# Expert-weight prefetch on the sync engine: separate release conditions for the two weight buffers of a slot

A Trainium2 kernel in raw Bass, reviewed for correctness before it was run.

## The reference

~~~python
import numpy as np
import jax
import jax.numpy as jnp
def _softmax(x, axis=-1):
    return jax.nn.softmax(x, axis=axis)
def _gelu(x):
    return jax.nn.gelu(x, approximate=True)
def _silu(x):
    return jax.nn.silu(x)
def _sigmoid(x):
    return jax.nn.sigmoid(x)
def _layernorm(x, axis=-1, eps=1e-05):
    m = jnp.mean(x, axis=axis, keepdims=True)
    v = jnp.var(x, axis=axis, keepdims=True)
    return (x - m) / jnp.sqrt(v + eps)
def _scatter_add(tgt, idx, src, axis=0):
    return tgt.at[idx].add(src)
def _segment_sum(src, seg, n):
    return jax.ops.segment_sum(src, seg, n)
kernel_name = 'mk_lm_tower_d1_tok_ids768_r4_19dda6'
def setup_inputs(seed: int=0):
    np.random.seed(seed)
    _w = jnp.asarray
    def _rec_inputs():
        import jax
        import jax.numpy as jnp
        _rk = jax.random.key(seed)
        x = jax.random.randint(jax.random.fold_in(_rk, 1), (8, 256), 0, 12565, jnp.int32)
        return x
    x = _rec_inputs()
    def _L0_tok_setup():
        import jax, jax.numpy as jnp
        import numpy as np
        VOCAB, RANK, D_MODEL = (12565, 64, 192)
        B, S = (8, 1024)
        key = jax.random.key(seed)
        k_ids, k_emb, k_proj = jax.random.split(key, 3)
        input_ids = jax.random.randint(k_ids, (B, S), 0, VOCAB)
        embed_table = jax.random.normal(k_emb, (VOCAB, RANK), dtype=jnp.float32) * 0.02
        proj_up = jax.random.normal(k_proj, (D_MODEL, RANK), dtype=jnp.float32) * 0.02
        return {'input_ids': input_ids, 'embed_table': embed_table, 'proj_up': proj_up}
    _L0_tok_all = _L0_tok_setup()
    _L0_tok_in = {k: v for k, v in _L0_tok_all.items() if k in ('embed_table', 'proj_up')}
    del _L0_tok_all
    def _L0_attn_setup():
        import jax, jax.numpy as jnp
        import numpy as np
        import math
        B, S, D = (4, 1024, 192)
        key = jax.random.key(seed)
        ks = jax.random.split(key, 7)
        sc = 0.02
        return {'x': jax.random.normal(ks[0], (B, S, D), dtype=jnp.float32), 'Wq': jax.random.normal(ks[1], (D, D), dtype=jnp.float32) * sc, 'bq': jax.random.normal(ks[2], (D,), dtype=jnp.float32) * sc, 'Wk': jax.random.normal(ks[3], (D, D), dtype=jnp.float32) * sc, 'bk': jax.random.normal(ks[4], (D,), dtype=jnp.float32) * sc, 'Wv': jax.random.normal(ks[5], (D, D), dtype=jnp.float32) * sc, 'bv': jax.random.normal(ks[6], (D,), dtype=jnp.float32) * sc}
    _L0_attn_all = _L0_attn_setup()
    _L0_attn_in = {k: v for k, v in _L0_attn_all.items() if k in ('Wq', 'bq', 'Wk', 'bk', 'Wv', 'bv')}
    del _L0_attn_all
    def _L0_ffn_setup():
        import jax, jax.numpy as jnp
        import numpy as np
        D = 192
        H = 768
        G = 4
        E = 4
        KG = 2
        KE = 1
        EPS = 1e-05
        key = jax.random.key(seed)
        ks = jax.random.split(key, 12)
        s = 0.02
        x = jax.random.normal(ks[0], (2, 256, D), dtype=jnp.float32)
        Wg = jax.random.normal(ks[1], (D, G), dtype=jnp.float32) * s
        bg = jnp.zeros((G,), jnp.float32)
        We = jax.random.normal(ks[2], (G, D, E), dtype=jnp.float32) * s
        be = jnp.zeros((G, E), jnp.float32)
        W1 = jax.random.normal(ks[3], (G, E, D, H), dtype=jnp.float32) * s
        b1 = jnp.zeros((G, E, H), jnp.float32)
        W2 = jax.random.normal(ks[4], (G, E, H, D), dtype=jnp.float32) * s
        b2 = jnp.zeros((G, E, D), jnp.float32)
        Wp = jax.random.normal(ks[5], (D, D), dtype=jnp.float32) * s
        bp = jnp.zeros((D,), jnp.float32)
        gamma = jnp.ones((D,), jnp.float32)
        beta = jnp.zeros((D,), jnp.float32)
        return {'x': x, 'Wg': Wg, 'bg': bg, 'We': We, 'be': be, 'W1': W1, 'b1': b1, 'W2': W2, 'b2': b2, 'Wp': Wp, 'bp': bp, 'gamma': gamma, 'beta': beta}
    _L0_ffn_all = _L0_ffn_setup()
    _L0_ffn_in = {k: v for k, v in _L0_ffn_all.items() if k in ('Wg', 'bg', 'We', 'be', 'W1', 'b1', 'W2', 'b2', 'Wp', 'bp', 'gamma', 'beta')}
    del _L0_ffn_all
    return {'x': x, 'L0_tok_embed_table': _L0_tok_in['embed_table'], 'L0_tok_proj_up': _L0_tok_in['proj_up'], 'L0_attn_Wq': _L0_attn_in['Wq'], 'L0_attn_bq': _L0_attn_in['bq'], 'L0_attn_Wk': _L0_attn_in['Wk'], 'L0_attn_bk': _L0_attn_in['bk'], 'L0_attn_Wv': _L0_attn_in['Wv'], 'L0_attn_bv': _L0_attn_in['bv'], 'L0_ffn_Wg': _L0_ffn_in['Wg'], 'L0_ffn_bg': _L0_ffn_in['bg'], 'L0_ffn_We': _L0_ffn_in['We'], 'L0_ffn_be': _L0_ffn_in['be'], 'L0_ffn_W1': _L0_ffn_in['W1'], 'L0_ffn_b1': _L0_ffn_in['b1'], 'L0_ffn_W2': _L0_ffn_in['W2'], 'L0_ffn_b2': _L0_ffn_in['b2'], 'L0_ffn_Wp': _L0_ffn_in['Wp'], 'L0_ffn_bp': _L0_ffn_in['bp'], 'L0_ffn_gamma': _L0_ffn_in['gamma'], 'L0_ffn_beta': _L0_ffn_in['beta']}
def reference(x, L0_tok_embed_table, L0_tok_proj_up, L0_attn_Wq, L0_attn_bq, L0_attn_Wk, L0_attn_bk, L0_attn_Wv, L0_attn_bv, L0_ffn_Wg, L0_ffn_bg, L0_ffn_We, L0_ffn_be, L0_ffn_W1, L0_ffn_b1, L0_ffn_W2, L0_ffn_b2, L0_ffn_Wp, L0_ffn_bp, L0_ffn_gamma, L0_ffn_beta):
    import jax
    import jax.numpy as jnp
    def _L0_tok_ref(input_ids, embed_table, proj_up):
        import jax, jax.numpy as jnp
        import numpy as np
        VOCAB, RANK, D_MODEL = (12565, 64, 192)
        B, S = (8, 1024)
        low = embed_table[input_ids]
        return jnp.einsum('bsr,dr->bsd', low, proj_up)
    def _L0_attn_ref(x, Wq, bq, Wk, bk, Wv, bv):
        import jax, jax.numpy as jnp
        import numpy as np
        import math
        B, S, D = (4, 1024, 192)
        q = jnp.einsum('bsd,ed->bse', x, Wq) + bq
        k = jnp.einsum('bsd,ed->bse', x, Wk) + bk
        v = jnp.einsum('bsd,ed->bse', x, Wv) + bv
        scale = 1.0 / math.sqrt(x.shape[-1])
        scores = jnp.einsum('bsd,btd->bst', q, k) * scale
        return jnp.einsum('bst,btd->bsd', scores, v)
    def _L0_ffn_ref(x, Wg, bg, We, be, W1, b1, W2, b2, Wp, bp, gamma, beta):
        import jax, jax.numpy as jnp
        import numpy as np
        D = 192
        H = 768
        G = 4
        E = 4
        KG = 2
        KE = 1
        EPS = 1e-05
        pg = jax.nn.softmax(jnp.einsum('bsd,dg->bsg', x, Wg) + bg, axis=-1)
        gw, gi = jax.lax.top_k(pg, KG)
        pe = jax.nn.softmax(jnp.einsum('bsd,gde->bsge', x, We) + be, axis=-1)
        ew, ei = jax.lax.top_k(pe, KE)
        h = jax.nn.gelu(jnp.einsum('bsd,gedh->bsgeh', x, W1) + b1, approximate=False)
        oe = jnp.einsum('bsgeh,gehf->bsgef', h, W2) + b2
        sel = jnp.take_along_axis(oe, ei[..., None], axis=3)
        grp = jnp.sum(sel * ew[..., None], axis=3)
        gsel = jnp.take_along_axis(grp, gi[..., None], axis=2)
        out = jnp.sum(gsel * gw[..., None], axis=2)
        y = jnp.einsum('bsd,df->bsf', out, Wp) + bp
        mu = jnp.mean(y, axis=-1, keepdims=True)
        var = jnp.mean(jnp.square(y - mu), axis=-1, keepdims=True)
        return (y - mu) * jax.lax.rsqrt(var + EPS) * gamma + beta
    h = _L0_tok_ref(x, L0_tok_embed_table, L0_tok_proj_up)
    h = h + _L0_attn_ref(_layernorm(h, axis=-1), L0_attn_Wq, L0_attn_bq, L0_attn_Wk, L0_attn_bk, L0_attn_Wv, L0_attn_bv)
    h = h + _L0_ffn_ref(_layernorm(h, axis=-1), L0_ffn_Wg, L0_ffn_bg, L0_ffn_We, L0_ffn_be, L0_ffn_W1, L0_ffn_b1, L0_ffn_W2, L0_ffn_b2, L0_ffn_Wp, L0_ffn_bp, L0_ffn_gamma, L0_ffn_beta)
    return h
_drawn_inputs = setup_inputs
def setup_inputs(seed=0):
    import zlib
    import numpy as np
    out = dict(_drawn_inputs(seed))
    spreads = {'L0_ffn_bg': (0.0, 0.8),
     'L0_ffn_be': (0.0, 0.302),
     'L0_ffn_b1': (0.0, 0.703),
     'L0_ffn_b2': (0.0, 0.1),
     'L0_ffn_bp': (0.0, 0.1),
     'L0_ffn_gamma': (1.0, 0.2),
     'L0_ffn_beta': (0.0, 0.1)}
    factors = {}
    for name, (base, spread) in spreads.items():
        noise = np.random.default_rng([zlib.crc32(name.encode()), seed]).standard_normal(out[name].shape)
        drawn = base * np.exp(spread * noise) if base else spread * noise
        out[name] = jnp.asarray(drawn.astype(out[name].dtype))
    for name, factor in factors.items():
        out[name] = (out[name] * factor).astype(out[name].dtype)
    return out
~~~

## The kernel before

This version passed the check below.

Parts that the change does not touch are left out, as marked.

~~~python
from contextlib import ExitStack
import numpy as np
import concourse.bass as bass
from concourse import mybir
F32 = mybir.dt.float32
F16 = mybir.dt.float16
BF16 = mybir.dt.bfloat16
I32 = mybir.dt.int32
U32 = mybir.dt.uint32
ALU = mybir.AluOpType
ACT = mybir.ActivationFunctionType
AX = mybir.AxisListType
P = 128
EPS = 1e-5
def at_least(eng, sem, count):
    if isinstance(count, int) and count <= 0:
        return
    eng.wait_ge(sem, count)
def lm_tower(nc, x, table, proj, Wq, bq, Wk, bk, Wv, bv, Wg, bg, We, be, W1, b1, W2, b2, Wp, bp, gamma, beta, out):
    B, S = x.shape
    VOCAB, RANK = table.shape
    D = proj.shape[0]
    G, E = We.shape[0], We.shape[2]
    H = W1.shape[3]
    NT = B * S // P
    TOKENS = NT * P
    CB = S // P
    DR = D - P
    D1 = D + 1
    R1 = RANK + 1
    DL = D + 4 * (1 + G)
    EX = G * E
    K = 2
    HC = H // P
    C = 1 + G
    SLOTS = 4
    ROUNDS = -(-(K * TOKENS // P + EX - 1) // SLOTS)
    ST = ROUNDS * SLOTS
    STP = ST + 2 * SLOTS
    GROUP = 8
    LOAD1, LOAD2 = 48, 16
    DG = D // DR
    BUSY = 9
    LATE = 3
    EARLY = (B - LATE) * CB
    FULL = K * TOKENS // P // SLOTS
    AHEAD = (FULL + 1) * SLOTS - 1
    assert (CB, RANK, K) == (2, 64, 2) and HC * P == H and S == CB * P
    ROW = 2 * D
    HB = HC // 2
    x_rows = nc.dram_tensor("x_rows", [TOKENS, ROW], F32).ap()
    y_rows = nc.dram_tensor("y_rows", [K * TOKENS + SLOTS * P, D], F32).ap()
    with ExitStack() as ctx:
        def sb(name, shape, dt=F32):
            return ctx.enter_context(nc.sbuf_tensor(name, shape, dt))
        def sem(name):
            return ctx.enter_context(nc.semaphore(name))
# ... lines 58 to 74 left out
        PT = sb("PT", [P, CB, DL])
# ... lines 76 to 106 left out
        mv = sb("mv", [P, 3 + LATE, CB, 2])
        ve = sb("ve", [P, 3 + LATE, CB])
        sd = sb("sd", [P, 3 + LATE, CB])
        rs = sb("rs", [P, 3 + LATE, CB])
        tn = sb("tn", [P, 3 + LATE, CB])
        lg = sb("lg", [P, NT * C, 4])
        runs_known, steps_known, pos_step = (sem(n) for n in ("runs_known", "steps_known", "pos_step"))
        rows_done = sem("rows_done")
        hot_own, hot_row = sem("hot_own"), sem("hot_row")
        experts_counted, experts_mm, tokens_known = (sem(n) for n in (
            "experts_counted", "experts_mm", "tokens_known"))
        lx = sb("lx", [P, NT * C, 4])
        r4 = sb("r4", [P, NT * C])
        pr = sb("pr", [P, NT, C, 4])
        pmax = sb("pmax", [P, NT, C])
        first = sb("first", [P, NT, C, 4])
        pr_v, first_v = (a[:, :, :, :].rearrange("p i c e -> p (i c) e") for a in (pr, first))
        pmax_v = pmax[:, :, :].rearrange("p i c -> p (i c)")
        key = sb("key", [P, NT * C, 4])
        kmax = sb("kmax", [P, NT * C])
        pg2 = sb("pg2", [P, NT, G])
        second = sb("second", [P, NT, G])
        gmax2 = sb("gmax2", [P, NT])
        sel = sb("sel", [P, K, NT, EX])
        both = sb("both", [P, NT, EX], BF16)
        wg_ = sb("wg_", [P, NT, G])
        wk = sb("wk", [P, K, NT])
        upto = sb("upto", [P, EX, NT])
        count_i = sb("count_i", [P, 2, EX], I32)
        tiles_e = sb("tiles_e", [P, EX])
        end_e = sb("end_e", [P, EX])
        unit = sb("unit", [P, EX])
        base_e = sb("base_e", [P, EX])
        run_i = sb("run_i", [P, 2, SLOTS - 1], I32)
        run = sb("run", [P, SLOTS - 1])
        run_end = sb("run_end", [P, SLOTS - 1])
        run_step = sb("run_step", [P, SLOTS - 1])
        skipped = sb("skipped", [P, SLOTS - 1])
        tile_of = sb("tile_of", [P, 1])
        beyond = sb("beyond", [P, SLOTS - 1, K * NT])
        moved = sb("moved", [P, K * NT])
        slot_h = sb("slot_h", [P, K * NT], F16)
        step_h = sb("step_h", [P, K * NT], F16)
        rows_h = sb("rows_h", [P, K * NT], F16)
        past = sb("past", [P, EX])
        expert_f = sb("expert_f", [P, 1])
        expert = sb("expert", [1, STP], I32)
        tiles_used = sb("tiles_used", [1, 1], I32)
        steps_loaded = sb("steps_loaded", [1, 1], I32)
        place = sb("place", [P, NT, EX])
        placed = sb("placed", [P, K, NT, EX])
        slot_f = sb("slot_f", [P, K * NT])
        slot_i = sb("slot_i", [P, K * NT], I32)
        slot_t = sb("slot_t", [P, 2, K * NT], I32)
        slot_p = sb("slot_p", [P, 2, K * NT])
        inv = sb("inv", [P, 4, ST])
        token_of = sb("token_of", [P, STP], I32)
        dest_of = sb("dest_of", [P, ST], I32)
        mixw = sb("mixw", [P, NT, D + EX + 1])
        wsel = sb("wsel", [P, NT, EX])
        xg = [sb(f"xg{u}", [P, ROW]) for u in range(SLOTS)]
        xs = [sb(f"xs{u}", [P, DG, P]) for u in range(2)]
        W1_s = [sb(f"W1_s{u}", [P, DG, H // 2]) for u in range(SLOTS)]
        b1_s = [sb(f"b1_s{u}", [P, HC]) for u in range(SLOTS)]
        W2_s = [sb(f"W2_s{u}", [P, HC, D]) for u in range(SLOTS)]
        hT = [sb(f"hT{u}", [P, H]) for u in range(2)]
        yo = [sb(f"yo{u}", [P, D]) for u in range(SLOTS)]
        ys = sb("ys", [P, K, NT, D])
        room = ys[:, 0, :, :].rearrange("p i d -> p (i d)").bitcast(F16)
        hot_lane = room[:, 0:K * NT * P].rearrange("p (m l) -> p m l", l=P)
        hot_tile = room[:, K * NT * P:K * NT * (P + ST)].rearrange("p (m t) -> p m t", t=ST)
        stats_w = sb("stats_w", [P, 2, 8])
        ss3, ve3, sd3_s, rs3, tn3 = (sb(n, [P, NT]) for n in ("ss3", "ve3", "sd3_s", "rs3", "tn3"))
        mixT_m = sb("mixT_m", [P, 2, P])
        mixT_r = sb("mixT_r", [DR + EX + 1, 2, P])
        idle = sb("idle", [P, 8])
        warm = sb("warm", [P, P])
        fin = ys[:, 0, :, :]
        pA = [ctx.enter_context(nc.psum_tensor(f"pA{u}", [P, 1024], F32)) for u in range(2)]
        pX = [ctx.enter_context(nc.psum_tensor(f"pX{u}", [P, 512], F32)) for u in range(2)]
        pY = [ctx.enter_context(nc.psum_tensor(f"pY{u}", [P, 512], F32)) for u in range(2)]
        def units(v, j):
            return pA[v][:, 512 * (j // HB) + j % HB * P:512 * (j // HB) + (j % HB + 1) * P]
        ps_low = pX[1][:, 0:P]
        ps_hc = pA[0][:, 512:512 + CB * D].rearrange("p (c d) -> p c d", c=CB)
        ps_lT = pA[1][0:R1, 0:CB * P]
        ps_g = pX[0][0:R1, 0:R1]
        ps_v = pX[0][0:R1, P:P + DL]
        ps_b = pY[0][0:R1, 0:DL]
        ps_o = pY[1][:, 0:CB * DL].rearrange("p (c d) -> p c d", c=CB)
        ps_pr = pA[1][:, 0:D]
        ps_mean = pA[1][0:D // 2, 512:512 + RANK]
        ps_w = [ps[0:D // 2, 0:2 * D].rearrange("p (b n) -> p b n", b=2) for ps in (pX[0], pY[0], pY[1])]
        ps_m2 = pY[1][0:RANK, 0:D]
        ps_vkqc = pY[0][0:D // 2, 0:6 * RANK].rearrange("p (m a r) -> p m a r", m=3, a=2)
        ps_gmean = pA[1][0:D // 2, 512 + P:512 + P + 4 * C]
        ps_M2g, ps_PTg = pA[1][0:R1, 512 + 2 * P:512 + 2 * P + 4 * C], pA[1][:, 512 + 3 * P:512 + 3 * P + 4 * C]
        ps_m1 = pY[1][0:R1, 0:R1]
        ps_2m, ps_2r = pY[0][:, D:D + EX], pY[0][0:DR, D + EX:D + 2 * EX]
        ps_2p = pY[1][0:EX, 0:D]
        ps_rank = pX[0][:, 0:NT * EX].rearrange("p (i e) -> p i e", e=EX)
        ps_tot = pX[1][:, 0:NT * EX].rearrange("p (e i) -> p e i", e=EX)
        ps_inv = pY[0][:, 0:ST]
        ps_expert_row = pY[1][0:1, 0:P]
        ps_experts = pY[1][0:1, 0:STP]
        def ps_y(i):
            banks = [pY[0], pY[1], pA[0][:, 0:512], pA[0][:, 512:1024], pA[1][:, 0:512], pA[1][:, 512:1024]]
            return banks[i // 2 % 6][:, i % 2 * D:(i % 2 + 1) * D]
        GROUPS = [(0, 4), (4, 8), (8, 12), (12, 14), (14, 16)]
        ROOT_AT = {hi + 4: (g, lo, hi) for g, (lo, hi) in enumerate(GROUPS)}
        ids_in = sem("ids_in")
        gathered = [sem(f"gathered{b}") for b in range(B)]
        proj_in, vkq_in, gate_in, tail_in, b2_in, b2p_in = (sem(n) for n in (
            "proj_in", "vkq_in", "gate_in", "tail_in", "b2_in", "b2p_in"))
        consts, idle_set, warm_set = sem("consts"), sem("idle_set"), sem("warm_set")
        dve_done = sem("dve_done")
        masks = sem("masks")
        zeros, PT_done = sem("zeros"), sem("PT_done")
        projT_mm, projT_ev, mean_mm, PcT_done, Pc_done = (sem(n) for n in (
            "projT_mm", "projT_ev", "mean_mm", "PcT_done", "Pc_done"))
        vkqT_mm, vkqT_ev, M2_mm, M2_ev, kq_mm, kq_ev, M1_mm, M1_ev, kq_bias = (sem(n) for n in (
            "vkqT_mm", "vkqT_ev", "M2_mm", "M2_ev", "kq_mm", "kq_ev", "M1_mm", "M1_ev", "kq_bias"))
        b2T_mm, b2T_ev, b2p_mm, b2p_ev = (sem(n) for n in ("b2T_mm", "b2T_ev", "b2p_mm", "b2p_ev"))
        low_mm, low_ev = sem("low_mm"), sem("low_ev")
        h_mm, h_read, l_done = sem("h_mm"), sem("h_read"), sem("l_done")
        var12, sd12 = sem("var12"), sem("sd12")
        lT_mm, lT_ev = sem("lT_mm"), sem("lT_ev")
        gram_mm, gram_ev = sem("gram_mm"), sem("gram_ev")
        gv_mm, gv_ev = sem("gv_mm"), sem("gv_ev")
        bb_mm, bb_ev = sem("bb_mm"), sem("bb_ev")
        att_mm, h2_ev, x2_done = sem("att_mm"), sem("h2_ev"), sem("x2_done")
        x2_out = sem("x2_out")
        norm2 = sem("norm2")
        gate_b_in, gmean_mm, gates_done, gates_mm = (sem(n) for n in ("gate_b_in", "gmean_mm", "gates_done", "gates_mm"))
        lg_ready, lg_exp = sem("lg_ready"), sem("lg_exp")
        picked, counted = sem("picked"), sem("counted")
        hot, inv_mm, routed, pool_done, slots_known, ends_known, experts_known, proj_twice = (sem(n) for n in (
            "hot", "inv_mm", "routed", "pool_done", "slots_known", "ends_known", "experts_known", "proj_twice"))
        resid = sem("resid")
        pool_passed = sem("pool_passed")
        tok_in = [sem(f"tok_in{u}") for u in range(SLOTS)]
        w1_in = [sem(f"w1_in{u}") for u in range(SLOTS)]
        w2_in = [sem(f"w2_in{u}") for u in range(SLOTS)]
        sent = [sem(f"sent{u}") for u in range(SLOTS)]
        xs_mm, xs_ev, up_mm, gelu_done, down_mm, y_ev = (sem(n) for n in (
            "xs_mm", "xs_ev", "up_mm", "gelu_done", "down_mm", "y_ev"))
        moe_done, y_half, pe_passed = sem("moe_done"), sem("y_half"), sem("pe_passed")
        ys_in = [sem(f"ys_in{b}") for b in range(B)]
        y1w, mix_done, mixT_mm, mixT_ev, proj_mm, fin_done, fin_out = (sem(n) for n in (
            "y1w", "mix_done", "mixT_mm", "mixT_ev", "proj_mm", "fin_done", "fin_out"))
        var3, sd3, squared, z_done, centred = (sem(n) for n in ("var3", "sd3", "squared", "z_done", "centred"))
        W1_e = W1.rearrange("g e d h -> (g e) d h")
        b1_e = b1.rearrange("g e h -> (g e) h")
        W2_e = W2.rearrange("g e (j p) d -> (g e) p j d", p=P)
        x_store = x_rows.rearrange("(p i) d -> p i d", i=NT)
        y_load = y_rows[0:K * TOKENS, :].rearrange("(k p i) d -> k p i d", k=K, i=NT)
        out_b = out.rearrange("b (p c) d -> b p c d", c=CB)
        STEPS = B + 3
        def stage(s, off):
            return 0 <= s - off < B
        def norms(s):
            return slice(0, 2 if stage(s, 3) else 1) if s < B else slice(3, 3 + LATE)
        def tiles_in_use(eng):
            eng.wait_ge(experts_known, 1)
            return eng.value_load(tiles_used[0:1, 0:1], min_val=FULL * SLOTS, max_val=ST)
        block = ctx.enter_context(nc.Block())
        @block.sync
        def _(sp):
            with nc.allow_non_contiguous_dma(reason="small weights and ids"):
                sp.dma_start(ids[:, :].rearrange("p (b c) -> p b c", c=CB),
                             x.rearrange("b (p c) -> p b c", c=CB)).then_inc(ids_in, 16)
                sp.dma_start(proj_s[:, :, 0, :], proj.rearrange("(p a) r -> p a r", a=2)).then_inc(proj_in, 16)
                for n, (w, b) in enumerate(((Wv, bv), (Wk, bk), (Wq, bq))):
                    sp.dma_start(vkq[:, n, :, 0:D], w.rearrange("(p a) d -> p a d", a=2)).then_inc(vkq_in, 16)
                for n, b in enumerate((bv, bk, bq)):
                    sp.dma_start(vkq[:, n, :, D:D1], b.rearrange("(p a o) -> p a o", a=2, o=1)).then_inc(vkq_in, 16)
                sp.wait_ge(zeros, 1)
                sp.dma_start(M2[RANK:R1, 0:D], bv.rearrange("(a d) -> a d", a=1)).then_inc(vkq_in, 16)
                we = We.rearrange("g d e -> d g e")
                sp.dma_start(gates[:, :, 0, :], Wg.rearrange("(p a) e -> p a e", a=2)).then_inc(gate_in, 16)
                for a in range(2):
                    sp.dma_start(gates[:, a, 1:C, :], we.rearrange("(p a) g e -> a p g e", a=2)[a]).then_inc(gate_in, 16)
                sp.dma_start(gate_b[:, 0, :], bg.partition_broadcast(P)).then_inc(gate_b_in, 16)
                sp.dma_start(gate_b[:, 1:C, :], be.partition_broadcast(P)).then_inc(gate_b_in, 16)
                sp.dma_start(b2_s[:, :], b2.rearrange("g e d -> (g e) d")).then_inc(b2_in, 16)
                sp.dma_start(Wp_m[:, :], Wp[0:P, :]).then_inc(b2_in, 16)
                sp.dma_start(Wp_r[0:DR, :], Wp[P:D, :]).then_inc(b2_in, 16)
                sp.dma_start(Wp_r[DR + EX:DR + EX + 1, :], bp.rearrange("(a d) -> a d", a=1)).then_inc(tail_in, 16)
                sp.dma_start(gam[:, :], gamma.partition_broadcast(P)).then_inc(tail_in, 16)
                sp.dma_start(bet[:, :], beta.partition_broadcast(P)).then_inc(tail_in, 16)
            for b in range(B):
                sp.wait_ge(x2_done, b + 1)
                rows = slice(CB * b, CB * b + CB)
                for twin in range(2):
                    sp.dma_start(x_store[:, rows, :].rearrange("p i (g n f) -> p i g n f", g=DG, n=2)[:, :, :, twin, :],
                                 x2[:, rows, :].rearrange("p i (g f) -> p i g f", g=DG)).then_inc(x2_out, 16)
            sp.wait_ge(b2p_ev, 1)
            sp.dma_start(Wp_r[DR:DR + EX, :], b2p[:, :]).then_inc(b2p_in, 16)
            sp.wait_ge(experts_known, 1)
            sp.wait_ge(runs_known, 1)
            def load(t, u):
                e = sp.value_load(expert[0:1, bass.ds(t, 1)], min_val=0, max_val=EX - 1)
                for n in range(2):
                    sp.dma_start(W1_s[u][n * DR:(n + 1) * DR, :, :], W1_e[bass.ds(e, 1), :, n * H // 2:(n + 1) * H // 2].rearrange(
                        "a (g f) h -> (a f) g h", g=DG)).then_inc(w1_in[u], 16)
                with nc.allow_non_contiguous_dma(reason="one expert's bias in columns"):
                    sp.dma_start(b1_s[u][:, :], b1_e[bass.ds(e, 1), :].rearrange("a (j p) -> p (a j)", p=P)).then_inc(w1_in[u], 16)
                sp.dma_start(W2_s[u][:, :, :], W2_e[bass.ds(e, 1)].rearrange("a p j d -> (a p) j d")).then_inc(w2_in[u], 16)
            for t in range(SLOTS):
                if t == SLOTS - 2:
                    sp.wait_ge(pool_passed, 2)
                load(t, t)
            def renew(t, v):
                new = sp.value_load(expert[0:1, bass.ds(t, 1)], min_val=0, max_val=EX - 1)
                old = sp.value_load(expert[0:1, bass.ds(t - SLOTS, 1)], min_val=0, max_val=EX - 1)
                with sp.If(new != old):
                    load(t, v)
                with sp.Else():
                    sp.sem_inc(w1_in[v], LOAD1)
                    sp.sem_inc(w2_in[v], LOAD2)
            def body(t, u):
                sp.wait_ge(down_mm, t)
                renew(t + SLOTS - 1, (u + SLOTS - 1) % SLOTS)
            for u in range(1, SLOTS):
                body(u, u)
            with sp.Fori(1, FULL) as i:
                for u in range(SLOTS):
                    body(i * SLOTS + u, u)
            used = tiles_in_use(sp)
            with sp.Fori(FULL, ROUNDS) as i:
                for u in range(SLOTS):
                    v = (u + SLOTS - 1) % SLOTS
                    with sp.If(used > i * SLOTS + u + SLOTS - 1):
                        sp.wait_ge(down_mm, i * SLOTS + u)
                        renew(i * SLOTS + u + SLOTS - 1, v)
            loaded = sp.value_load(steps_loaded[0:1, 0:1], min_val=AHEAD, max_val=ST)
            for u in range(SLOTS):
                sp.wait_ge(w1_in[u], (loaded + (SLOTS - 1 - u)) // SLOTS * LOAD1)
            for u in range(SLOTS):
                sp.wait_ge(sent[u], (used + (SLOTS - 1 - u)) // SLOTS * 16)
            sp.sem_inc(moe_done, 1)
            for b in range(B):
                sp.dma_start(ys[:, :, CB * b:CB * b + CB, :].rearrange("p k i d -> p k (i d)"),
                             y_load[:, :, CB * b:CB * b + CB, :].rearrange("k p i d -> p k (i d)")).then_inc(ys_in[b], 16)
            for b in range(B):
                sp.wait_ge(fin_done, b + 1)
                sp.dma_start(out_b[b], fin[:, CB * b:CB * b + CB, :]).then_inc(fin_out, 16)
            sp.wait_ge(fin_out, 16 * B)
        @block.gpsimd
        def _(pool):
            iota = dict(allow_small_or_imprecise_dtypes=True)
            pool.iota(diff[:, :], [[1, P]], base=0, channel_multiplier=-1, **iota).then_inc(consts, 1)
            pool.iota(step_i[:, 0:1], [[0, 1]], base=0, channel_multiplier=1).then_inc(consts, 1)
            pool.wait_ge(ids_in, 16)
            for i in range(NT):
                pool.indirect_dma_start(emb[:, i, :], None, table, bass.IndirectOffsetOnAxis(
                    ap=ids[:, i:i + 1].bitcast(U32), axis=0)).then_inc(gathered[i // CB], 16)
            pool.iota(lane[:, :], [[1, P]], base=0, channel_multiplier=0, **iota).then_inc(consts, 1)
            pool.iota(rank4[:, :], [[-1, G]], base=G, channel_multiplier=0, **iota).then_inc(consts, 1)
            pool.iota(fill[:, :], [[-1, SLOTS - 1]], base=SLOTS - 1, channel_multiplier=0, **iota).then_inc(consts, 1)
            pool.iota(row_id[:, 0, :], [[1, NT]], base=1, channel_multiplier=NT, **iota).then_inc(consts, 1)
            pool.iota(row_id[:, 1, :], [[-1, NT]], base=-1, channel_multiplier=-NT, **iota).then_inc(consts, 1)
            pool.iota(dump[:, :, :], [[0, ROUNDS], [P, SLOTS]], base=K * TOKENS, channel_multiplier=1, **iota).then_inc(consts, 1)
            pool.memset(token_of[:, ST:STP], 0).then_inc(consts, 1)
            for i in range(NT):
                if i % CB == 0:
                    pool.wait_ge(norm2, i // CB + 1)
                ins = pool.tensor_scalar(x2[:, i, 0:D], h2[:, i, :], mu2[:, i:i + 1], rs2[:, i:i + 1], ALU.subtract, ALU.mult)
                if i % CB == CB - 1:
                    ins.then_inc(x2_done, 1)
            pool.wait_ge(ends_known, 1)
            pool.wait_ge(masks, 3)
            pool.wait_ge(runs_known, 1)
            steps = [0]
            def linked(ins):
                steps[0] += 1
                ins.then_inc(pool_done, 1)
                pool.wait_ge(pool_done, steps[0])
            linked(pool.tensor_tensor(skipped[:, :], later[:, :], run[:, :], ALU.mult))
            into = step_f[:, 0:1]
            for k in range(SLOTS - 1):
                linked(pool.tensor_tensor(tile_of[:, :], into, skipped[:, k:k + 1], ALU.add))
                into = tile_of[:, :]
            linked(pool.tensor_tensor(past[:, :], tile_of[:, :].to_broadcast([P, EX]), end_e[:, :], ALU.subtract))
            linked(pool.tensor_scalar(past[:, :], past[:, :], 0.0, None, ALU.is_ge))
            width = EX // 2
            while width:
                into = past[:, 0:width] if width > 1 else expert_f[:, :]
                linked(pool.tensor_tensor(into, past[:, 0:width], past[:, width:2 * width], ALU.add))
                width //= 2
            pool.tensor_scalar(expert_f[:, :], expert_f[:, :], float(EX - 1), None, ALU.min).then_inc(experts_counted, 1)
            pool.tensor_copy(rows_h[:, :], row_id[:, :, :].rearrange("p k i -> p (k i)")).then_inc(rows_done, 1)
            pool.wait_ge(rows_done, 1)
            for q in range(K * NT // GROUP):
                ms = slice(q * GROUP, (q + 1) * GROUP)
                pool.wait_ge(hot_own, q + 1)
                pool.tensor_tensor(hot_tile[:, ms, :], hot_tile[:, ms, :],
                                   rows_h[:, ms].unsqueeze(2).to_broadcast([P, GROUP, ST]), ALU.mult).then_inc(hot_row, 1)
            pool.wait_ge(tokens_known, 1)
            pool.wait_ge(x2_out, 32 * B)
            def gather(t):
                u = t % SLOTS
                at_least(pool, xs_mm, t - SLOTS + 1)
                pool.indirect_dma_start(xg[u][:, :], None, x_rows, bass.IndirectOffsetOnAxis(
                    ap=token_of[:, t:t + 1].bitcast(U32), axis=0)).then_inc(tok_in[u], 16)
            def scatter(t):
                u = t % SLOTS
                pool.wait_ge(y_ev, t + 1)
                pool.indirect_dma_start(y_rows, bass.IndirectOffsetOnAxis(
                    ap=dest_of[:, t:t + 1].bitcast(U32), axis=0), yo[u][:, :], None).then_inc(sent[u], 16)
            for t in range(SLOTS):
                gather(t)
                pool.sem_inc(pool_passed, 1)
            pool.wait_ge(tail_in, 48)
            pool.wait_ge(x2_done, B)
            pool.tensor_tensor(h2[:, :, :], h2[:, :, :], bet[:, :].unsqueeze(1).to_broadcast([P, NT, D]),
                               ALU.add).then_inc(resid, 1)
            pool.wait_ge(routed, 1)
            used = tiles_in_use(pool)
            loaded = pool.value_load(steps_loaded[0:1, 0:1], min_val=AHEAD, max_val=ST)
            gather(SLOTS)
            gather(SLOTS + 1)
            for t in range(ST):
                ahead = t + SLOTS + 2
                if ahead < FULL * SLOTS + 2:
                    gather(ahead)
                elif ahead < ST + 2:
                    with pool.If(used > ahead - 2):
                        gather(ahead)
                if t < FULL * SLOTS:
                    scatter(t)
                else:
                    with pool.If(used > t):
                        scatter(t)
            for u in range(SLOTS):
                pool.wait_ge(w2_in[u], (loaded + (SLOTS - 1 - u)) // SLOTS * LOAD2)
                pool.wait_ge(tok_in[u], (used + (SLOTS + 1 - u)) // SLOTS * 16)
        @block.scalar
        def _(act):
            def copy(dst, src, s=None):
                ins = nc.scalar.activation(dst, src, ACT.Copy)
                if s is not None:
                    ins.then_inc(s, 1)
            loads = [0]
            def load_table(function):
                loads[0] += 1
                nc.scalar.activation(idle[:, loads[0]:loads[0] + 1], idle[:, 0:1], function)
            def exponentials(lo, hi):
                act.wait_ge(lg_ready, 1 if lo == 0 else 2)
                nc.scalar.activation(lg[:, C * lo:C * hi, :], lx[:, C * lo:C * hi, :], ACT.Exp).then_inc(lg_exp, 1)
            act.wait_ge(projT_mm, 1)
            act.wait_ge(zeros, 1)
            copy(projT[:, :].rearrange("q (p a) -> q a p", a=2), ps_pr.rearrange("q (a p) -> q a p", a=2), projT_ev)
            act.wait_ge(projT_ev, 1)
            for c in range(CB):
                rows = slice(c * RANK, (c + 1) * RANK)
                copy(PT[rows, c, 0:D], projT[rows, :], PT_done)
            act.wait_ge(idle_set, 1)
            load_table(ACT.Sqrt)
            def low_turned(b):
                act.wait_ge(low_mm, b + 1)
                copy(lowT[:, b, :], ps_low, low_ev)
            def roots(s, count):
                act.wait_ge(var12, count)
                nc.scalar.activation(sd[:, norms(s), :], ve[:, norms(s), :], ACT.Sqrt).then_inc(sd12, 1)
            low_turned(0)
            for s in range(STEPS):
                if s == 0:
                    for m in range(3):
                        act.wait_ge(vkqT_mm, m + 1)
                        copy(vkqT[:, m, :, :], ps_w[m], vkqT_ev)
                if stage(s, 2):
                    b = s - 2
                    act.wait_ge(gram_mm, b + 1)
                    at_least(act, gv_mm, b - 1)
                    copy(gram[0:R1, b % 2, :], ps_g, gram_ev)
                    act.wait_ge(lT_mm, b + 1)
                    at_least(act, att_mm, b - 1)
                    copy(lT[0:R1, b % 2, :], ps_lT, lT_ev)
                if stage(s, 0) and s > 0:
                    low_turned(s)
                if s == B + 1:
                    exponentials(0, EARLY)
                if stage(s, 3):
                    b = s - 3
                    act.wait_ge(att_mm, b + 1)
                    copy(h2[:, CB * b:CB * b + CB, :], ps_o[:, :, 0:D])
                    copy(raw[:, CB * b:CB * b + CB, :], ps_o[:, :, D:DL], h2_ev)
                if stage(s, 2):
                    b = s - 2
                    act.wait_ge(gv_mm, b + 1)
                    at_least(act, bb_mm, b - 1)
                    copy(gv[0:R1, b % 2, :], ps_v, gv_ev)
                    act.wait_ge(bb_mm, b + 1)
                    at_least(act, att_mm, b - 1)
                    copy(bb[0:R1, b % 2, :], ps_b, bb_ev)
                if s < B:
                    roots(s, s + 1)
                if s == 1:
                    act.wait_ge(M2_mm, 1)
                    copy(M2[0:RANK, 0:D].rearrange("q (p a) -> q a p", a=2), ps_m2.rearrange("q (a p) -> q a p", a=2), M2_ev)
                    act.wait_ge(kq_mm, 1)
                    copy(vkqc[:, :, :, 0:RANK], ps_vkqc, kq_ev)
                    act.wait_ge(M1_mm, 1)
                    nc.scalar.activation(M1T[0:R1, :], ps_m1, ACT.Copy, scale=float(D) ** -0.5).then_inc(M1_ev, 1)
                    act.wait_ge(gates_mm, 1)
                    copy(M2[0:R1, D:DL], ps_M2g, M2_ev)
                    for c in range(CB):
                        rows = slice(c * RANK, (c + 1) * RANK)
                        copy(PT[rows, c, D:DL], ps_PTg[rows, :], PT_done)
                if s == B:
                    load_table(ACT.Exp)
                if s == B + 1:
                    load_table(ACT.Sqrt)
            roots(B + 2, B + 1)
            load_table(ACT.Exp)
            act.wait_ge(b2T_mm, 1)
            copy(b2T_m[:, :], ps_2m)
            copy(b2T_r[:, :], ps_2r, b2T_ev)
            exponentials(EARLY, NT)
            load_table(ACT.Gelu)
            act.wait_ge(b2p_mm, 1)
            copy(b2p[:, :], ps_2p, b2p_ev)
            act.wait_ge(experts_mm, 1)
            copy(expert[:, :], ps_experts)
            copy(tiles_used[:, :], end_e[0:1, EX - 1:EX], experts_known)
            def body(t, u, loads):
                v = u % 2
                act.wait_ge(up_mm, t + 1)
                at_least(act, down_mm, t - 1)
                act.wait_ge(w1_in[u], loads)
                for j in range(HC):
                    ins = nc.scalar.activation(hT[v][:, j * P:(j + 1) * P], units(v, j), ACT.Gelu, bias=b1_s[u][:, j:j + 1])
                ins.then_inc(gelu_done, 1)
            for u in range(SLOTS):
                body(u, u, LOAD1)
# ... lines 543 to 574 left out
        def _(dve):
# ... lines 576 to 626 left out
            V = nc.vector
            def exponents(lo, hi, n):
                rows = slice(C * lo, C * hi)
                N = C * (hi - lo)
# ... lines 631 to 637 left out
            def probabilities(lo, hi, n):
                rows = slice(C * lo, C * hi)
                N = C * (hi - lo)
# ... lines 641 to 799 left out
            def body(t, u, i):
                v = u % 2
                turned(t + 2, v)
                dve.wait_ge(down_mm, t + 1)
                at_least(dve, sent[u], 16 * i)
                V.tensor_copy(yo[u][:, :], pY[0][:, 0:D]).then_inc(y_half, 1)
# ... lines 806 to 862 left out
        def _(pe):
# ... lines 864 to 1006 left out
            def up(t, u, loads):
                v = u % 2
                pe.wait_ge(xs_ev, t + 1)
                pe.wait_ge(w1_in[u], loads)
                at_least(pe, gelu_done, t - 1)
                pe.sem_inc(pe_passed, 1)
                for g in range(DG):
# ... lines 1014 to 1018 left out
            def down(t, u, loads):
                v = u % 2
                pe.wait_ge(w2_in[u], loads)
                pe.wait_ge(gelu_done, t + 1)
                at_least(pe, y_ev, t)
                pe.sem_inc(pe_passed, 1)
                for j in range(HC):
                    for n, rows in enumerate(half_rows):
                        mm = pe.matmul(pY[n][:, 0:D], hT[v][rows, j * P:(j + 1) * P], W2_s[u][rows, j, :],
                                       start=(j == 0), stop=(j == HC - 1))
                mm.then_inc(down_mm, 1)
            turn(0, 0, 16)
            up(0, 0, LOAD1)
# ... lines 1032 to 1068 left out
_INS = ["x", "L0_tok_embed_table", "L0_tok_proj_up", "L0_attn_Wq", "L0_attn_bq", "L0_attn_Wk", "L0_attn_bk", "L0_attn_Wv",
        "L0_attn_bv", "L0_ffn_Wg", "L0_ffn_bg", "L0_ffn_We", "L0_ffn_be", "L0_ffn_W1", "L0_ffn_b1", "L0_ffn_W2",
        "L0_ffn_b2", "L0_ffn_Wp", "L0_ffn_bp", "L0_ffn_gamma", "L0_ffn_beta"]
def kernel(**inputs):
# ... lines 1073 to 1076 left out
    for name in _INS:
        a = np.ascontiguousarray(inputs[name])
        arrays[f"in_{name}_dram"] = a
        args.append(nc.dram_tensor(f"in_{name}_dram", a.shape, mybir.dt.from_np(a.dtype), kind="ExternalInput").ap())
    shape = (*inputs["x"].shape, inputs["L0_tok_proj_up"].shape[0])
    out = nc.dram_tensor("out_0_dram", shape, F32, kind="ExternalOutput").ap()
# ... lines 1083 to 1086 left out
~~~

## The change

The expert loop keeps four slots of weights, and the sync engine refills a slot three steps ahead of its use. The first-layer weights and bias of a slot are free once that step's Gelu has finished, while the second-layer weights are free only after its down projection. The change splits the load in two, so that W1 and b1 start after `gelu_done` and W2 after `down_mm`. It also reuses the expert index already read for the comparison instead of reading it again.

~~~diff
--- before.py
+++ after.py
@@ -303,31 +303,36 @@
             sp.wait_ge(b2p_ev, 1)
             sp.dma_start(Wp_r[DR:DR + EX, :], b2p[:, :]).then_inc(b2p_in, 16)
             sp.wait_ge(experts_known, 1)
             sp.wait_ge(runs_known, 1)
-            def load(t, u):
-                e = sp.value_load(expert[0:1, bass.ds(t, 1)], min_val=0, max_val=EX - 1)
+            def load_w1(e, u):
                 for n in range(2):
                     sp.dma_start(W1_s[u][n * DR:(n + 1) * DR, :, :], W1_e[bass.ds(e, 1), :, n * H // 2:(n + 1) * H // 2].rearrange(
                         "a (g f) h -> (a f) g h", g=DG)).then_inc(w1_in[u], 16)
                 with nc.allow_non_contiguous_dma(reason="one expert's bias in columns"):
                     sp.dma_start(b1_s[u][:, :], b1_e[bass.ds(e, 1), :].rearrange("a (j p) -> p (a j)", p=P)).then_inc(w1_in[u], 16)
+            def load_w2(e, u):
                 sp.dma_start(W2_s[u][:, :, :], W2_e[bass.ds(e, 1)].rearrange("a p j d -> (a p) j d")).then_inc(w2_in[u], 16)
             for t in range(SLOTS):
                 if t == SLOTS - 2:
                     sp.wait_ge(pool_passed, 2)
-                load(t, t)
-            def renew(t, v):
+                e = sp.value_load(expert[0:1, bass.ds(t, 1)], min_val=0, max_val=EX - 1)
+                load_w1(e, t)
+                load_w2(e, t)
+            def renew(t, v, free):
                 new = sp.value_load(expert[0:1, bass.ds(t, 1)], min_val=0, max_val=EX - 1)
                 old = sp.value_load(expert[0:1, bass.ds(t - SLOTS, 1)], min_val=0, max_val=EX - 1)
+                sp.wait_ge(gelu_done, free)
                 with sp.If(new != old):
-                    load(t, v)
+                    load_w1(new, v)
+                    sp.wait_ge(down_mm, free)
+                    load_w2(new, v)
                 with sp.Else():
                     sp.sem_inc(w1_in[v], LOAD1)
+                    sp.wait_ge(down_mm, free)
                     sp.sem_inc(w2_in[v], LOAD2)
             def body(t, u):
-                sp.wait_ge(down_mm, t)
-                renew(t + SLOTS - 1, (u + SLOTS - 1) % SLOTS)
+                renew(t + SLOTS - 1, (u + SLOTS - 1) % SLOTS, t)
             for u in range(1, SLOTS):
                 body(u, u)
             with sp.Fori(1, FULL) as i:
                 for u in range(SLOTS):
@@ -336,10 +341,9 @@
             with sp.Fori(FULL, ROUNDS) as i:
                 for u in range(SLOTS):
                     v = (u + SLOTS - 1) % SLOTS
                     with sp.If(used > i * SLOTS + u + SLOTS - 1):
-                        sp.wait_ge(down_mm, i * SLOTS + u)
-                        renew(i * SLOTS + u + SLOTS - 1, v)
+                        renew(i * SLOTS + u + SLOTS - 1, v, i * SLOTS + u)
             loaded = sp.value_load(steps_loaded[0:1, 0:1], min_val=AHEAD, max_val=ST)
             for u in range(SLOTS):
                 sp.wait_ge(w1_in[u], (loaded + (SLOTS - 1 - u)) // SLOTS * LOAD1)
             for u in range(SLOTS):
~~~

## The check

The check is the build for the chip, then a run in the instruction-level simulator with its race detector on. The run must end, and the outputs must be finite and agree with the reference within bounds. The ways it can end:

A. it passes
B. a data race: two accesses to the same memory (SBUF, PSUM or DRAM) that nothing orders, a PSUM bank conflict among them
C. a semaphore race: a wait that different increments can meet, or an increment or clear that is not ordered with a wait and can change what the wait sees
D. deadlock or hang: instructions wait on each other for ever, whether the build finds the cycle, the simulator stops, or the run times out
E. NaN or inf turns up in an output or on the way
F. wrong values: finite, but they differ from the reference by more than the check allows
G. a read of memory that was never written or still holds another tile's data, or an access out of bounds
H. the build refuses the kernel: no space, an operand or instruction that the hardware rules do not allow, or a check of the builder such as low-precision accumulation
I. the chip stops the program with an error

## The review, before the run

**W1_s, the buffer now overwritten earlier.** `renew(t + SLOTS - 1, ..., t)` refills slot (t+3)%4, which step t-1 used last. The reader is PE in `up(t-1)`. ACT starts the Gelu of step t-1 only after `act.wait_ge(up_mm, t + 1)`, which is `up_mm >= t` for that step. It then reads every `units(v, j)`, so `up_mm` must already cover all the up matmuls. The Trainium skill's TensorE page says matmuls end in program order. Thus `sp.wait_ge(gelu_done, free)` with free = t orders all reads of W1_s[v] before the DMA. Example: t=1 loads step 4 into slot 0 after `gelu_done >= 1`, which means step 0's up and Gelu are over.

**b1_s.** Its only visible reader is the Gelu bias, `bias=b1_s[u][:, j:j+1]`. `ins.then_inc(gelu_done, 1)` sits on the last of the six activations of an in-order engine. PE already relies on that same increment to read all of hT, so it covers all six bias reads.

**W2_s.** It is read by `down(t-1)`. Both the load and the `sem_inc` on `w2_in` still follow `sp.wait_ge(down_mm, free)`, in each branch. The condition is the old one.

**Counts.** The If arm gives w1_in 3×16 = 48 and w2_in 16. The Else arm gives LOAD1 = 48 and LOAD2 = 16. One renewal per step is kept, so PE, ACT and the final SP and Pool waits see the same totals.

**Overlap on one semaphore.** The skill's DMA page warns about two DMAs in flight on one semaphore.
- Step t-1's waits on w1_in, `pe.wait_ge(w1_in[u], loads)` and ACT's, both come before its `gelu_done`. All earlier increments have therefore landed and both waits have passed before SP adds more.
- For w2_in, PE's wait precedes `down_mm`, as before.

**gelu_done as a new wait on SP.** The only visible producer is ACT, one increment per step, and the count only rises. PE waiting on it too is harmless, since a wait consumes nothing.

**Deadlock.** `gelu_done >= t` always precedes `down_mm >= t`. Down of step t-1 needs W2 of t-1 and hT, never W1 of t+3, so the wait between the two loads closes no cycle.

**Trips.** FULL = 2·2048/128/4 = 8. The unconditional trips reach t = 31 and wait for 31. `tiles_used` has minimum 32, so those Gelus run. They load steps up to 34, matching AHEAD = 35. Later trips load step t+3 only under `used > i * SLOTS + u + SLOTS - 1`, so step t-1 surely exists.

**Hidden reliance on the old pacing.** A wait on w1_in used to imply that `down_mm` had reached the slot's previous step.
- ACT protects hT with its own `at_least(act, down_mm, t - 1)`, a stronger bound.
- PE protects pA with `at_least(pe, gelu_done, t - 1)` and pY with `at_least(pe, y_ev, t)`.
- DVE waits on `down_mm` and `sent` directly.

None of these leans on w1_in.

**Registers and branches.** `new` is loaded before the If and used inside it. The first use of `free` is the Gelu wait outside the If, so any computed value dominates both arms. `expert` is written once and SP has waited for `experts_known`, so reading it before the slot wait is safe. There is one value_load fewer than before in the loading arm. Waits on a register inside an If already existed in the last loop.

**Startup, shapes, numerics.** The first four loads keep their order around `pool_passed`. The DMA shapes, the experts chosen and all arithmetic are the same, and the skip test still compares with the slot's previous step.

**Least trust.** The early W1 overwrite deserves it, because part of `up` and the ACT loop around `body` are not shown. A second reader of W1_s or a second increment of `gelu_done` there would break the argument, but PE's own waits on `gelu_done` need exactly one increment per step.

A 0.92, B 0.03, C 0.015, D 0.01, E 0.002, F 0.01, G 0.003, H 0.01, I 0.0

Forecast: A

## The result

The version passed the check.

## An earlier try

An earlier version of this change failed with a semaphore race:

~~~text
SemaphoreRace: SP (I-241) increments semaphore 191:w1_in0 from 48 to 96 and is not ordered after PE (I-3323)'s wait for it >= 48, which can be met by SP (I-114) (incremented it to 16), SP (I-119) (incremented it to 32), SP (I-124) (incremented it to 48) and also by this update: on hardware the wait may pass after either.
~~~

From that version to this one:

~~~diff
--- before.py
+++ after.py
@@ -315,25 +315,26 @@
             for t in range(SLOTS):
                 if t == SLOTS - 2:
                     sp.wait_ge(pool_passed, 2)
                 e = sp.value_load(expert[0:1, bass.ds(t, 1)], min_val=0, max_val=EX - 1)
                 load_w1(e, t)
                 load_w2(e, t)
             def renew(t, v, free):
                 new = sp.value_load(expert[0:1, bass.ds(t, 1)], min_val=0, max_val=EX - 1)
                 old = sp.value_load(expert[0:1, bass.ds(t - SLOTS, 1)], min_val=0, max_val=EX - 1)
+                sp.wait_ge(gelu_done, free)
                 with sp.If(new != old):
-                    sp.wait_ge(gelu_done, free)
                     load_w1(new, v)
                     sp.wait_ge(down_mm, free)
                     load_w2(new, v)
                 with sp.Else():
                     sp.sem_inc(w1_in[v], LOAD1)
+                    sp.wait_ge(down_mm, free)
                     sp.sem_inc(w2_in[v], LOAD2)
             def body(t, u):
                 renew(t + SLOTS - 1, (u + SLOTS - 1) % SLOTS, t)
             for u in range(1, SLOTS):
                 body(u, u)
             with sp.Fori(1, FULL) as i:
                 for u in range(SLOTS):
                     body(i * SLOTS + u, u)
             used = tiles_in_use(sp)
~~~

## Why

The change lets the sync engine refill `W1_s` and `b1_s` of a slot before that slot's down projection ends. Three things must hold: no reader remains on the early buffers, no waiter remains on `w1_in`, and the same holds later for `W2_s` and `w2_in`.

**The increment of `w1_in`, the riskiest place.** The earlier try decides it. There `sp.wait_ge(gelu_done, free)` stood inside the If arm, and the Else arm ran `sp.sem_inc(w1_in[v], LOAD1)` with no wait before it. That arm moves no data, so it can look safe unguarded. The tool reported an increment "from 48 to 96" on `w1_in0`. A single step of 48 is LOAD1, hence the Else arm. The first load of slot 0 gives 48, so this is its first renewal, `renew(4, 0, 1)` at t = 1.

PE's wait for 48 was meant to be met by three DMA completions of 16. An unheld SP could supply 48 while those DMAs were still in flight. PE could then multiply by weights that had not landed.

In this version the wait precedes the If, so both arms stand behind it:
- At t = 1, `gelu_done >= 1` means that ACT has finished step 0.
- Before that Gelu, ACT passed `act.wait_ge(w1_in[u], loads)` and its wait on `up_mm`.
- PE passed `pe.wait_ge(w1_in[u], loads)` before the matmuls that `up_mm` counts.

So both waiters are through, and the first 48 has landed, when SP adds more.

**The increment of `w2_in`.** The earlier Else arm also lacked a wait here; the printed error names only `w1_in0`. The Gelu wait alone would not be enough. `down` takes `pe.wait_ge(w2_in[u], loads)` on PE, and ACT's `gelu_done` says nothing about whether PE has passed it. `sp.wait_ge(down_mm, free)` in the Else arm closes this, because `down_mm` rises on the last matmul after that wait. A version with the moved Gelu wait but without this one was not run; by the code it would be the same kind of race.

**The data.** `W1_s` is read by the up matmuls, which ACT waits for. `b1_s` is read as `bias=b1_s[u][:, j:j + 1]`, and `gelu_done` sits on the last of the six activations. `W2_s` is still overwritten only after `sp.wait_ge(down_mm, free)`. With `free` one too low, step t-1's up matmuls and Gelu could still be reading `W1_s` and `b1_s` during the refill. That slip was not run.

**Counts and progress.** Each renewal adds 48 to `w1_in` and 16 to `w2_in` in either arm, so the final waits keep their totals. On SP the Gelu wait comes first and the `down_mm` wait second. In the steps, Gelu t-1 also comes before down t-1. Neither needs the weights of step t+3, so no cycle forms, and the run ended.

**What is not settled.** Two waits were put right at once, so the runs do not separate them. Both versions behave alike in the If arm, and the error came from the Else arm. No printed output shows how often each arm was taken. No timing is shown, so any gain is unmeasured.

## On a chip

The simulator pass covers the drawn inputs and says nothing of the time saved. By the Trainium skill's DMA page, intermediate values of a semaphore shared by DMAs do not tell which bytes have landed; the visible waits take whole loads of 48 or 16, and SP starts a slot's next load only after the visible waits of PE and ACT on the load before it have passed, so the code shows no new exposure there. No chip run is shown.

## The review in hindsight

The forecast was right. The deciding step was on `w1_in`: "All earlier increments have therefore landed and both waits have passed before SP adds more." That is exactly the ordering which the earlier try lacked in its Else arm. The review also checked that the `w2_in` wait stands "in each branch".

There is one gap. The review mentions the Gelu wait's place outside the If in its remark on registers: "any computed value dominates both arms". That remark is not wrong, but the place matters more because the wait must hold back the Else arm's `sp.sem_inc(w1_in[v], LOAD1)`, which has no DMA behind it. The review did not work out what an unguarded `sem_inc` would do, and it gave the least trust to the early W1 overwrite, with 0.03 on a data race against 0.015 on a semaphore race. The earlier try failed on the increment.

## What to carry to other kernels

When a load may be skipped and its semaphore raised by hand instead, guard the skip arm like the load arm: an increment with no data behind it can still satisfy an earlier wait meant for DMAs in flight. When one release condition is split in two, check for each semaphore that the loads raise that, before the next increment, every engine's previous wait on it has passed or all the increments which that wait counts have landed, as well as that the buffer's readers are done. Compare the two arms of each branch for waits, not only for equal counts.
